# A change to a kernel

A Trainium2 kernel in raw Bass. Each change is traced through the code before it is run; then its result is given, and at the end why.

## The inputs

From the reference program:

~~~python
kernel_name = 'mk_macaron_d1_jaxref_r4_429858'
_drawn_inputs = setup_inputs
def setup_inputs(seed: int=0):
    np.random.seed(seed)
    _w = jnp.asarray
    def _L0_attn_setup():
        import jax, jax.numpy as jnp
        import numpy as np
        def _sin_rpe(Lq, d_model, dtype):
            inv_freq = 1.0 / 10000.0 ** (jnp.arange(0, d_model, 2, dtype=jnp.float32) / d_model)
            pos = jnp.arange(-(Lq - 1), Lq, dtype=jnp.float32)
            ang = pos[:, None] * inv_freq[None, :]
            emb = jnp.zeros((2 * Lq - 1, d_model), dtype=jnp.float32)
            emb = emb.at[:, 0::2].set(jnp.sin(ang)).at[:, 1::2].set(jnp.cos(ang))
            return emb.astype(dtype)
        def _rel_shift(x):
            B, H, Lq, Lr = x.shape
            xp = jnp.concatenate([jnp.zeros((B, H, Lq, 1), x.dtype), x], axis=-1)
            xp = xp.reshape(B, H, Lr + 1, Lq)
            return xp[:, :, 1:].reshape(B, H, Lq, Lr)[..., Lr - Lq:]
        key = jax.random.key(seed)
        ks = jax.random.split(key, 7)
        B, Lq, D, H = (1, 512, 256, 16)
        d_head = D // H
        s = 0.02
        return {'w': jax.random.normal(ks[0], (B, Lq, D), jnp.float32), 'Wq': jax.random.normal(ks[1], (D, D), jnp.float32) * s, 'Wk': jax.random.normal(ks[2], (D, D), jnp.float32) * s, 'Wv': jax.random.normal(ks[3], (D, D), jnp.float32) * s, 'Wr': jax.random.normal(ks[4], (D, D), jnp.float32) * s, 'u_bias': jax.random.normal(ks[5], (H, d_head), jnp.float32) * 0.02, 'v_bias': jax.random.normal(ks[6], (H, d_head), jnp.float32) * 0.02}
    _L0_attn_in = _L0_attn_setup()
    def _L0_ffn_setup():
        import jax, jax.numpy as jnp
        import numpy as np
        TOP_K = 2
        key = jax.random.key(seed)
        k1, k2, k3, k4 = jax.random.split(key, 4)
        B_, S, D = (4, 2048, 256)
        E, R = (8, 16)
        x = jax.random.normal(k1, (B_, S, D), dtype=jnp.float32)
        Wg = jax.random.normal(k2, (D, E), dtype=jnp.float32) * 0.02
        A = jax.random.normal(k3, (E, D, R), dtype=jnp.float32) * 0.02
        Bm = jax.random.normal(k4, (E, R, D), dtype=jnp.float32) * 0.02
        return {'x': x, 'Wg': Wg, 'A': A, 'B': Bm}
    _L0_ffn_in = _L0_ffn_setup()
    _d = {'L0_attn_w': _L0_attn_in['w'], 'L0_attn_Wq': _L0_attn_in['Wq'], 'L0_attn_Wk': _L0_attn_in['Wk'], 'L0_attn_Wv': _L0_attn_in['Wv'], 'L0_attn_Wr': _L0_attn_in['Wr'], 'L0_attn_u_bias': _L0_attn_in['u_bias'], 'L0_attn_v_bias': _L0_attn_in['v_bias'], 'L0_ffn_Wg': _L0_ffn_in['Wg'], 'L0_ffn_A': _L0_ffn_in['A'], 'L0_ffn_B': _L0_ffn_in['B']}
    _x0 = _d['L0_attn_w']
    _d['L0_attn_w'] = jax.random.normal(jax.random.fold_in(jax.random.key(seed), 1), (2, 2048, 256), dtype=_x0.dtype)
    del _x0
    return _d
def setup_inputs(seed=0):
    import zlib
    import numpy as np
    out = dict(_drawn_inputs(seed))
    spreads = {}
    factors = {'L0_attn_Wq': 8.0,
     'L0_attn_Wk': 8.0,
     'L0_attn_Wv': 7.583,
     'L0_attn_Wr': 8.0,
     'L0_attn_u_bias': 8.0,
     'L0_attn_v_bias': 8.0,
     'L0_ffn_Wg': 3.617,
     'L0_ffn_A': 3.114,
     'L0_ffn_B': 3.123}
    for name, (base, spread) in spreads.items():
        noise = np.random.default_rng([zlib.crc32(name.encode()), seed]).standard_normal(out[name].shape)
        drawn = base * np.exp(spread * noise) if base else spread * noise
        out[name] = jnp.asarray(drawn.astype(out[name].dtype))
    for name, factor in factors.items():
        out[name] = (out[name] * factor).astype(out[name].dtype)
    return out
~~~

## The kernel

This version passes the check below. Parts that the changes do not touch are left out, as marked.

~~~python
from contextlib import ExitStack
import concourse.bass as bass
from concourse import mybir
ALU = mybir.AluOpType
ACT = mybir.ActivationFunctionType
AX = mybir.AxisListType
F32 = mybir.dt.float32
BF16 = mybir.dt.bfloat16
U32 = mybir.dt.uint32
P = 128
Q_PARTS = (0, 0, 0, 1, 1, 2)
K_PARTS = (0, 1, 2, 0, 1, 0)
EPS = 1e-5
def build_program(nc, x, wq_t, wk_t, wv_t, wr_t, u_bias, v_bias, w_in, w_out, pos_t, ident, fold, iota, out):
    NB, L, D = x.shape
    E = iota.shape[2]
    ER = w_out.shape[0]
    R = ER // E
    H, DH = 16, D // 16
    KT = D // P
    NI = L // P
    NPOS = 2 * L
    WIN = L + P
    TG = 4
    GT = TG * P
    GB = L // GT
    NG = NB * GB
    HEADS = NB * H
    STACK = len(Q_PARTS) * DH
    VW = 32
    SCALE = float(DH) ** -0.5
    NEG = -3.0e38
    BANK = 512
    assert (P, D, DH, KT, ER) == (128, 256, 16, 2, 128)
    ctx = ExitStack()
    with ctx:
        def sb(name, shape, dt=F32):
            return ctx.enter_context(nc.sbuf_tensor(name, shape, dt))
        def sem(name):
            return ctx.enter_context(nc.semaphore(name))
        def banks(c, tag):
            return [c.enter_context(nc.psum_tensor(f"bank{i}_{tag}", [P, BANK], F32)) for i in range(8)]
        qu_parts = nc.dram_tensor("qu_parts", (3, HEADS * DH, L), BF16, kind="Internal").ap()
        qv_parts = nc.dram_tensor("qv_parts", (3, HEADS * DH, L), BF16, kind="Internal").ap()
        k_parts = nc.dram_tensor("k_parts", (3, HEADS * DH, L), BF16, kind="Internal").ap()
        pos_parts = nc.dram_tensor("pos_parts", (3, H * DH, NPOS), BF16, kind="Internal").ap()
        v_heads = nc.dram_tensor("v_heads", (HEADS, P, NI * VW), F32, kind="Internal").ap()
        x_one = nc.dram_tensor("x_one", (NB, L, D), F32, kind="Internal").ap()
        attended = nc.dram_tensor("attended", (HEADS, P, NI * DH), F32, kind="Internal").ap()
# ... lines 50 to 53 left out
        def token_tiles(ap):
            return ap.rearrange("b (n p) d -> p (b n) d", p=P)
        def by_head(ap):
            return ap.rearrange("p (h d) -> p h d", h=H)
        NORM_STEPS = 2 * TG + 1
        FFN_STEPS = NORM_STEPS + 3 * TG + 7
        LANES = 2
        NPAIR = GB // LANES
        def in_step(*lanes):
            while lanes:
                lanes = [lane for lane in lanes if next(lane, "ended") != "ended"]
        def ffn_buffers(c, bank, tag, lane):
            def s(name, shape, dt=F32):
                return c.enter_context(nc.sbuf_tensor(f"{name}_{tag}", shape, dt))
            return dict(
                bank=bank[4 * lane:4 * lane + 4],
                norm=s("normed", [P, TG, D]), norm_t=s("normed_t", [P, KT, GT]),
                stats=s("stats", [P, TG, 6]), mean_var=s("mean_var", [P, TG, 2]), rstd=s("rstd", [P, TG]),
                var=s("var", [P, TG]), root=s("root", [P, TG]),
                logits=s("logits", [P, TG, E]), top=s("top", [P, TG, 8]), top_i=s("top_i", [P, TG, 8], U32),
                top_f=s("top_f", [P, TG, 2]), diff=s("diff", [P, TG]), ex=s("ex", [P, TG]),
                den=s("den", [P, TG]), w=s("w_top", [P, 2, TG]), mask=s("mask", [P, 2, TG, E]),
                gate=s("gate", [P, TG, E]), hw=s("hw", [P, TG, ER]), hw_t=s("hw_t", [P, GT]))
        def ffn_sems(tag):
            names = ("var", "rooted", "normed", "norm_tp", "norm_t", "hidden", "diff", "exp", "gated", "gated_tp", "gated_t",
                     "ffn", "chain", "y")
            return {n: sem(f"{n}_{tag}") for n in names}
        def wait_apart(eng, semaphore, count):
            eng.wait_ge(semaphore, count)
            eng.nop(nofuse=True)
# ... lines 84 to 101 left out
        def pairs(one_bank, width):
            return one_bank[:, 0:2 * width].rearrange("p (t c) -> p t c", t=2)
        def root(act, B, S, no):
            act.wait_ge(S["var"], no)
            act.activation(B["root"][:, :], B["var"][:, :], ACT.Sqrt).then_inc(S["rooted"], 1)
# ... lines 107 to 178 left out
        def transpose_normed(pe, B, transposed):
            for kt in range(KT):
                for t in range(TG):
                    last = pe.matmul(B["bank"][kt][:, t * P:(t + 1) * P], lhsT=B["norm"][:, t, kt * P:(kt + 1) * P],
                                     rhs=ident_sb[:, :], is_transpose=True, start=True, stop=True)
                last.then_inc(transposed, 1)
# ... lines 185 to 207 left out
        with ExitStack() as c1:
            def s1(name, shape, dt=F32):
                return c1.enter_context(nc.sbuf_tensor(name, shape, dt))
# ... lines 211 to 215 left out
            NPJ = 2 * KT
            NSPLIT = 3 * KT
            NPC = NPOS // BANK
            NSTEP = NORM_STEPS + FFN_STEPS
            bank = banks(c1, "one")
            LB, LS = [], []
            for lane in range(LANES):
                tag = f"one{lane}"
                LB.append(dict(ffn_buffers(c1, bank, tag, lane), x_one=s1(f"x_one_sb{lane}", [P, TG, D]),
                               v=s1(f"v_sb{lane}", [P, H, TG, VW]), proj=s1(f"proj{lane}", [P, NPJ, BANK]),
                               part=s1(f"part{lane}", [P, NSPLIT, 3, BANK], BF16),
                               rest=s1(f"rest{lane}", [P, NSPLIT, BANK])))
                names = ("normed2", "norm2_tp", "norm2_t", "projected", "proj_out", "v_projected", "v_out",
# ... lines 229 to 236 left out
            def _(sp):
                def load_pos(c):
                    sp.dma_start(pos_sb[:, c % 2],
                                 pos_t[:, c * BANK:(c + 1) * BANK].rearrange("(k p) n -> p k n", p=P))\
                        .then_inc(pos_loaded[c % 2], 16)
                sp.dma_start(wr_sb[:, :, :], wr_t.rearrange("(k p) n -> p k n", p=P)).then_inc(w_loaded, 16)
                load_pos(0)
                load_pos(1)
                for dst, src in ((w_in_sb, w_in), (wq_sb, wq_t), (wk_sb, wk_t), (wv_sb, wv_t)):
                    sp.dma_start(dst[:, :, :], src.rearrange("(k p) n -> p k n", p=P)).then_inc(w_loaded, 16)
                for dst, src in ((w_out_sb, w_out), (ident_sb, ident), (fold_sb, fold), (iota_sb, iota)):
                    sp.dma_start(dst.ap(), src).then_inc(w_loaded, 16)
                with nc.allow_non_contiguous_dma(reason="512 biases"):
                    for i, b in enumerate((u_bias, v_bias)):
                        sp.dma_start(bias_sb[:, i, :], b.rearrange("(k p) -> p k", p=P)).then_inc(w_loaded, 16)
                for b in range(NB):
                    sp.dma_start(x_all[:, b * NI:(b + 1) * NI, :], x[b].rearrange("(n p) d -> p n d", p=P))\
                      .then_inc(x_loaded, 16)
                for S in LS:
                    for s in S["stored"] + [S["v_stored"], S["x_one_stored"]]:
                        sp.sem_inc(s, 16)
                for c in range(NPC):
                    for m, (B, S) in enumerate(zip(LB, LS)):
                        sp.wait_ge(S["part3"], c + 1)
                        sp.dma_start(pos_parts[:, m * P:(m + 1) * P,
                                               c * BANK:(c + 1) * BANK].rearrange("s r n -> r s n"),
                                     B["part"][:, 0]).then_inc(S["stored"][0], 16)
                    if c + 2 < NPC:
                        for S in LS:
                            sp.wait_ge(S["projected"], c + 1)
                        load_pos(c + 2)
                def stores(lane, b, q, n):
                    B, S = LB[lane], LS[lane]
                    sp.wait_ge(S["y"], (n + 1) * TG)
                    sp.dma_start(token_tiles(x_one)[:, bass.ds((b * GB + q) * TG, TG), :], B["x_one"][:, :, :])\
                      .then_inc(S["x_one_stored"], 16)
                    yield
                    for j in range(NSPLIT):
                        sp.wait_ge(S["part3"], n * NSPLIT + (NPC + j + 1))
                        dst = (qu_parts, qv_parts, k_parts)[j // KT]
                        rows = bass.ds(b * (H * DH) + (j % KT) * P, P)
                        sp.dma_start(dst[:, rows, bass.ds(q * GT, GT)].rearrange("s r n -> r s n"), B["part"][:, j])\
                          .then_inc(S["stored"][j], 16)
                        yield
                    sp.wait_ge(S["v_out"], (n + 1) * TG)
                    sp.dma_start(v_heads[bass.ds(b * H, H), :, bass.ds(q * (TG * VW), TG * VW)]
                                 .rearrange("h p n -> p h n"),
                                 B["v"][:, :, :, :].rearrange("p h t w -> p h (t w)")).then_inc(S["v_stored"], 16)
                with sp.Fori(0, NB) as b:
                    with sp.Fori(0, NPAIR) as pair:
                        in_step(*(stores(lane, b, pair * LANES + lane, b * NPAIR + pair) for lane in range(LANES)))
                for S in LS:
                    for j in range(NSPLIT):
                        sp.wait_ge(S["stored"][j], 16 * (1 + NB * NPAIR + (NPC if j == 0 else 0)))
                    sp.wait_ge(S["v_stored"], 16 * (1 + NB * NPAIR))
                    sp.wait_ge(S["x_one_stored"], 16 * (1 + NB * NPAIR))
            @block.tensor
            def _(pe):
                pe.wait_ge(w_loaded, 16 * 11)
                for c in range(NPC):
                    pe.wait_ge(pos_loaded[c % 2], 16 * (c // 2 + 1))
                    for m, (B, S) in enumerate(zip(LB, LS)):
                        if c:
                            pe.wait_ge(S["proj_out"], c)
                        for kt in range(KT):
                            last = pe.matmul(B["bank"][2][:, :], lhsT=wr_sb[:, kt, m * P:(m + 1) * P],
                                             rhs=pos_sb[:, c % 2, kt, :], start=(kt == 0), stop=(kt == KT - 1))
                        last.then_inc(S["projected"], 1)
                for S in LS:
                    pe.wait_ge(S["proj_out"], NPC)
                def group(lane, n):
                    B, S = LB[lane], LS[lane]
                    yield from ffn_pe(pe, B, S, n, w_in_sb, w_out_sb)
                    yield
                    pe.wait_ge(S["normed2"], n * TG + TG)
                    transpose_normed(pe, B, S["norm2_tp"])
                    yield
                    pe.wait_ge(S["norm2_t"], n * KT + KT)
                    for i in range(NPJ):
                        w_sb, m = (wq_sb, wk_sb)[i // KT], i % KT
                        for kt in range(KT):
                            last = pe.matmul(B["bank"][(2, 3, 0, 1)[i]][:, :], lhsT=w_sb[:, kt, m * P:(m + 1) * P],
                                             rhs=B["norm_t"][:, kt, :], start=(kt == 0), stop=(kt == KT - 1))
                        last.then_inc(S["projected"], 1)
                    yield
                    pe.wait_ge(S["proj_out"], n * NPJ + (NPC + KT))
                    for i in range(2):
                        for t in (2 * i, 2 * i + 1):
                            for kt in range(KT):
                                last = pe.matmul(pairs(B["bank"][2 + i], D)[:, t % 2, :],
                                                 lhsT=B["norm_t"][:, kt, t * P:(t + 1) * P],
                                                 rhs=wv_sb[:, kt, :], start=(kt == 0), stop=(kt == KT - 1))
                        last.then_inc(S["v_projected"], 1)
                    yield
                    pe.wait_ge(S["proj_out"], n * NPJ + (NPC + NPJ))
                    pe.wait_ge(S["v_out"], (n + 1) * TG)
                with pe.Fori(0, NB * NPAIR) as n:
                    in_step(*(group(lane, n) for lane in range(LANES)))
            @block.scalar
            def _(act):
                act.wait_ge(w_loaded, 16 * 11)
                for S in LS:
                    act.wait_ge(S["v_padded"], 2)
                for c in range(NPC):
                    for m, (B, S) in enumerate(zip(LB, LS)):
                        act.wait_ge(S["projected"], c + 1)
                        if c:
                            act.wait_ge(S["rest1"], c)
                        act.copy(B["proj"][:, 0, :], B["bank"][2][:, :]).then_inc(S["proj_out"], 1)
                        act.wait_ge(S["proj_out"], c + 1)
                        act.wait_ge(S["stored"][0], 16 * (c + 1))
                        act.activation(B["part"][:, 0, 0, :], B["proj"][:, 0, :], ACT.Identity, scale=-1.0, bias=0.0)\
                            .then_inc(S["part1"], 1)
                def group(lane, n):
                    B, S = LB[lane], LS[lane]
                    yield from ffn_act(act, B, S, n, 2 * n + 1)
                    yield
                    root(act, B, S, 2 * n + 2)
                    yield
                    for kt in range(KT):
                        act.wait_ge(S["norm2_tp"], n * KT + (kt + 1))
                        act.copy(B["norm_t"][:, kt, :], B["bank"][kt][:, :]).then_inc(S["norm2_t"], 1)
                    yield
                    act.wait_ge(S["rest1"], n * NSPLIT + NPC)
                    for i in range(NPJ):
                        act.wait_ge(S["projected"], n * NPJ + (NPC + i + 1))
                        act.copy(B["proj"][:, i, :], B["bank"][(2, 3, 0, 1)[i]][:, :]).then_inc(S["proj_out"], 1)
                    yield
                    for j in range(NSPLIT):
                        i = j % KT + (KT if j >= 2 * KT else 0)
                        act.wait_ge(S["proj_out"], n * NPJ + (NPC + i + 1))
                        act.wait_ge(S["stored"][j], 16 * (n + (1 + (NPC if j == 0 else 0))))
                        act.activation(B["part"][:, j, 0, :], B["proj"][:, i, :], ACT.Identity,
                                       scale=1.0 if j < 2 * KT else -1.0,
                                       bias=bias_sb[:, j // KT, i:i + 1] if j < 2 * KT else 0.0)\
                            .then_inc(S["part1"], 1)
                        yield
                    for t in range(TG):
                        act.wait_ge(S["v_projected"], 2 * n + (t // 2 + 1))
                        if t == 0:
                            act.wait_ge(S["v_stored"], 16 * (n + 1))
                        act.copy(B["v"][:, :, t, 0:DH], by_head(pairs(B["bank"][2 + t // 2], D)[:, t % 2, :]))\
                           .then_inc(S["v_out"], 1)
                with act.Fori(0, NB * NPAIR) as n:
                    in_step(*(group(lane, n) for lane in range(LANES)))
            @block.vector
            def _(dve):
                def rest_1(B, S, n, slot, i, by, op):
                    dve.wait_ge(S["part1"], n + 1)
                    dve.scalar_tensor_tensor(B["rest"][:, slot, :], B["proj"][:, i, :], by, B["part"][:, slot, 0, :],
                                             op, ALU.subtract).then_inc(S["rest1"], 1)
                dve.wait_ge(w_loaded, 16 * 11)
                for c in range(NPC):
                    for B, S in zip(LB, LS):
                        if c:
                            dve.wait_ge(S["part3"], c)
                        rest_1(B, S, c, 0, 0, -1.0, ALU.mult)
                for S in LS:
                    dve.wait_ge(S["part3"], NPC)
                dve.wait_ge(x_loaded, 16 * NB)
                def group(lane, b, q, n):
                    B, S = LB[lane], LS[lane]
                    base = n * NSTEP
                    def y_tile(t):
                        return by_head(B["x_one"][:, t, :])
                    yield from ffn_dve(dve, B, S, n, base, 2 * n + 1,
                                       lambda t: by_head(x_all[:, b * NI + q * TG + t, :]), y_tile, S["x_one_stored"])
                    yield
                    wait_apart(dve, S["y"], (n + 1) * TG)
                    yield from layer_norm(dve, B, S, base + FFN_STEPS, 2 * n + 2, y_tile, S["normed2"])
                    yield
                    for j in range(NSPLIT):
                        i = j % KT + (KT if j >= 2 * KT else 0)
                        dve.wait_ge(S["part3"], n * NSPLIT + (NPC + j - (NSPLIT - 1)))
                        rest_1(B, S, n * NSPLIT + (NPC + j), j, i,
                               bias_sb[:, j // KT, i:i + 1] if j < 2 * KT else -1.0,
                               ALU.add if j < 2 * KT else ALU.mult)
                        yield
                with dve.Fori(0, NB) as b:
                    with dve.Fori(0, NPAIR) as pair:
                        in_step(*(group(lane, b, pair * LANES + lane, b * NPAIR + pair) for lane in range(LANES)))
            @block.gpsimd
            def _(pool):
                for B, S in zip(LB, LS):
                    pool.memset(B["v"][:, :, :, DH:VW], 0.0).then_inc(S["v_padded"], 1)
                for B, S in zip(LB, LS):
                    pool.wait_ge(S["v_padded"], 1)
                    pool.memset(B["v"][:, :, :, DH:DH + 1], 1.0).then_inc(S["v_padded"], 1)
                def parts_2_and_3(B, S, n, slot):
                    wait_apart(pool, S["rest1"], n + 1)
                    pool.tensor_copy(B["part"][:, slot, 1, :], B["rest"][:, slot, :]).then_inc(S["part2"], 1)
                    pool.wait_ge(S["part2"], n + 1)
                    pool.tensor_tensor(B["part"][:, slot, 2, :], B["rest"][:, slot, :], B["part"][:, slot, 1, :],
                                       ALU.subtract).then_inc(S["part3"], 1)
                for c in range(NPC):
                    for B, S in zip(LB, LS):
                        parts_2_and_3(B, S, c, 0)
                with pool.Fori(0, NB * NPAIR) as n:
                    for j in range(NSPLIT):
                        for B, S in zip(LB, LS):
                            parts_2_and_3(B, S, n * NSPLIT + (NPC + j), j)
        with ExitStack() as c2:
            def s2(name, shape, dt=F32):
                return c2.enter_context(nc.sbuf_tensor(name, shape, dt))
            def ps2(name, width):
                return c2.enter_context(nc.psum_tensor(name, [P, width], F32))
            QUAD = 32
            MWIN = L + QUAD
            CLUSTER = 4
            MOVE_ORDER = [CLUSTER * c + i for i in range(CLUSTER) for c in range(QUAD // CLUSTER)]
            FT = 4
            SRC, DST, HALVES = 2, 3, 2
            NK, NH = L // BANK, 2
            HALF = L // NH
            TILES, GROUPS = HEADS * NI, HEADS * NI // FT
            ITEMS = FT * NK + 1
            NT = 12 * NI
            FIRST, STEPS = 4, 2
            PAIR = NB * NI
            POS_AHEAD, AC_AHEAD = 11, 2
            GQ = FT * P
            QVW = GQ + 16
            PSL = 4
            assert FIRST + STEPS * NT < TILES - 3 * NI // 2 and NT % (FT * DST) == 0 and NT % (2 * PAIR) == 0
            qu = [s2(f"qu{i}", [STACK, GQ], BF16) for i in range(2)]
            qv = [s2(f"qv{i}", [STACK, QVW], BF16) for i in range(2)]
            ks = [s2(f"ks{u}", [STACK, L], BF16) for u in range(2)]
            pos = [s2(f"pos{u}", [STACK, NPOS], BF16) for u in range(2)]
            vs = [s2(f"vs{u}", [P, NI, VW]) for u in range(2)]
            to_move = s2("to_move", [P, SRC * FT, MWIN])
            score = s2("score", [P, DST * FT, L])
            low = s2("low", [P, DST * FT, NH])
            prob_t = s2("prob_t", [P, PSL, BANK])
            acc_sb = s2("acc_sb", [P, FT * P])
            rden = s2("rden", [P, FT])
            head_out = s2("head_out", [P, 2, NI, DH])
            POS = [ps2(f"pos_bank{i}", BANK) for i in range(3)]
            AC = ps2("ac_bank", HALF)
            PT = [ps2(f"pt_bank{i}", BANK) for i in range(2)]
            ACC = ps2("acc_bank", FT * P)
            qu_loaded = [sem(f"qu_loaded{i}") for i in range(2)]
            qv_loaded = [sem(f"qv_loaded{i}") for i in range(2)]
            ks_loaded = [sem(f"ks_loaded{u}") for u in range(2)]
            pos_loaded = [sem(f"head_pos_loaded{u}") for u in range(2)]
            vs_loaded = [sem(f"vs_loaded{u}") for u in range(2)]
            output_stored = [sem(f"output_stored{u}") for u in range(2)]
            moved = [sem(f"moved{i}") for i in range(DST)]
            pos_full, pos_out = sem("pos_full"), sem("pos_out")
            ac_full, added, exped = sem("ac_full"), sem("added"), sem("exped")
            turned, weighed = sem("turned"), sem("weighed")
            copied, copied_act = sem("copied"), sem("copied_act")
            acc_out, fin_full, fin_used, inverted = sem("acc_out"), sem("fin_full"), sem("fin_used"), sem("inverted")
            block = c2.enter_context(nc.Block())
            NLOAD = 16 * len(Q_PARTS)
            def tile_steps(eng, body, past):
                for k in range(FIRST):
                    body(0, k)
                with eng.Fori(0, STEPS) as step:
                    for k in range(FIRST, FIRST + NT):
                        body(step, k)
                for k in range(FIRST, TILES - STEPS * NT + past):
                    body(STEPS, k)
            def there(step, n, per_step=NT, total=TILES):
                return not isinstance(step, int) or 0 <= step * per_step + n < total
            def group_there(step, j):
                return there(step, j, NT // FT, GROUPS)
            def head_there(step, h):
                return there(step, h, NT // NI, HEADS)
            def tile(step, k):
                return step * NT + k
            def group(step, j):
                return step * (NT // FT) + j
            def use_of_two(step, n, per_step):
                return step * (per_step // 2) + n // 2
            def wait_copied(eng, step, k, c):
                done, names = (copied_act, BY_ACT) if (k % FT, c) in BY_ACT else (copied, BY_DVE)
                eng.wait_ge(done, group(step, k // FT) * len(names) + (names.index((k % FT, c)) + 1))
            def use_of_dst(step, j):
                return step * (NT // FT // DST) + j // DST
            def slot(k):
                return k % (DST * FT)
            MADE_AT = (range(0), range(0, 6), range(6, 12), range(12, ITEMS))
            FOLD_AT = MADE_AT[1].stop
            ACT_COPIES = ((1, 3), (), (3,), (3,))
            COPIES = [(k, c) for k in range(FT) for c in range(NK)]
            BY_ACT = [(k, c) for k, c in COPIES if c in ACT_COPIES[k]]
            BY_DVE = [(k, c) for k, c in COPIES if c not in ACT_COPIES[k]]
            def fold_no(k):
                return (k - FT - 1) // FT
            def ring(m):
                return POS[(m + (m >= FOLD_AT)) % 3]
            def made_at(k, h):
                items = MADE_AT[k % FT]
                middle = (items.start + items.stop) // 2
                return range(items.start, middle) if h == 0 else range(middle, items.stop)
            @block.gpsimd
            def _(pool):
                def move(step, j):
                    wait_apart(pool, pos_out, group(step, j) * ITEMS + ITEMS)
                    if there(step, FT * (j - DST)):
                        wait_apart(pool, turned, tile(step, FT * (j - DST + 1)) * NK)
                    src, dst = j % SRC * FT, j % DST * FT
                    for s in MOVE_ORDER:
                        pool.dma_start(score[s::QUAD, dst:dst + FT, :],
                                       to_move[s::QUAD, src:src + FT, QUAD - 1 - s:QUAD - 1 - s + L])\
                            .then_inc(moved[j % DST], 16)
                for j in range(DST):
                    move(0, j)
                with pool.Fori(0, STEPS) as step:
                    for j in range(DST, DST + NT // FT):
                        move(step, j)
                for j in range(DST, GROUPS - STEPS * (NT // FT)):
                    move(STEPS, j)
            @block.sync
            def _(sp):
                def load_stacked(dst, src, order, row, lo, n, loaded):
                    for i, part in enumerate(order):
                        sp.dma_start(dst[i * DH:(i + 1) * DH, 0:n],
                                     src[part, bass.ds(row, DH), lo:lo + n]).then_inc(loaded, 16)
                def head(step, h):
                    return h % NB * H + step * (NT // PAIR) + h // NB
                def load_qu(step, j):
                    load_stacked(qu[j % 2], qu_parts, Q_PARTS, head(step, j // FT) * DH, j % FT * GQ, GQ, qu_loaded[j % 2])
                def load_qv(step, j):
                    load_stacked(qv[j % 2], qv_parts, Q_PARTS, head(step, j // FT) * DH, j % FT * GQ,
                                 GQ if j % FT == FT - 1 else QVW, qv_loaded[j % 2])
                def load_ks(step, h):
                    load_stacked(ks[h % 2], k_parts, K_PARTS, head(step, h) * DH, 0, L, ks_loaded[h % 2])
                def load_pos(step, pair, blocks):
                    for i in blocks:
                        sp.dma_start(pos[pair % 2][i * DH:(i + 1) * DH, :],
                                     pos_parts[K_PARTS[i], bass.ds((step * (NT // PAIR) + pair) * DH, DH), :])\
                            .then_inc(pos_loaded[pair % 2], 16)
                def load_vs(step, h):
                    sp.dma_start(vs[h % 2][:, :, :].rearrange("p t w -> p (t w)"),
                                 v_heads[bass.ds(head(step, h), 1), :, :].rearrange("o p n -> p (o n)"))\
                        .then_inc(vs_loaded[h % 2], 16)
                def store(step, h):
                    sp.dma_start(attended[bass.ds(head(step, h), 1), :, :].rearrange("o p n -> p (o n)"),
                                 head_out[:, h % 2].rearrange("p t d -> p (t d)")).then_inc(output_stored[h % 2], 16)
                POS_BLOCK_AT = (4, 6, 7, 8, 10, 11)
                def positions_made(step, k):
                    wait_apart(sp, pos_full, group(step, k // FT) * ITEMS + (k % FT + 1) * NK + (k % FT == FT - 1))
                def contents_made(step, k):
                    wait_apart(sp, ac_full, tile(step, k) * NH + NH)
                def body(step, k):
                    j = (k + POS_AHEAD + 5) // FT
                    if k % FT == 0 and group_there(step, j):
                        positions_made(step, k + POS_AHEAD)
                        load_qv(step, j)
                    pair = k // PAIR + 1
                    if k % PAIR in POS_BLOCK_AT and there(step, pair * PAIR):
                        if k % PAIR == POS_BLOCK_AT[0]:
                            positions_made(step, k + POS_AHEAD)
                        load_pos(step, pair, [POS_BLOCK_AT.index(k % PAIR)])
                    j = (k + AC_AHEAD + 5) // FT
                    if k % FT == 1 and group_there(step, j):
                        contents_made(step, k + AC_AHEAD)
                        load_qu(step, j)
                    h = (k + AC_AHEAD + 17) // NI
                    if k % NI == 13 and head_there(step, h):
                        contents_made(step, k + AC_AHEAD)
                        load_ks(step, h)
                    h = k // NI + 1
                    if k % NI == 0 and k and head_there(step, h):
                        wait_apart(sp, weighed, tile(step, k) * NK)
                        load_vs(step, h)
                    h = (k - 3) // NI - 1
                    if k % NI == 3 and head_there(step, h):
                        wait_apart(sp, fin_used, group(step, (h + 1) * FT))
                        store(step, h)
                for u in range(2):
                    sp.sem_inc(output_stored[u], 16)
                load_pos(0, 0, range(len(K_PARTS)))
                load_qv(0, 0)
                load_qv(0, 1)
                load_ks(0, 0)
                load_qu(0, 0)
                load_vs(0, 0)
                load_qu(0, 1)
                load_ks(0, 1)
                load_vs(0, 1)
                for j in (2, 3):
                    positions_made(0, FT * (j - 1) - 1)
                    load_qv(0, j)
                tile_steps(sp, body, 4)
                for u in range(2):
                    sp.wait_ge(output_stored[u], 16 * (HEADS // 2) + 16)
            @block.tensor
            def _(pe):
                def quads(dst, col, step, k, first, width):
                    u, i = k // PAIR % 2, k % NI
                    for row in range(0, P, QUAD):
                        moves = P - QUAD - row
                        split = min(max((i + 1) * P - moves - first, 0), width)
                        at = (NI - 1 - i) * P + moves + first
                        for lo, hi, ahead in ((0, split, 0), (split, width, 1)):
                            if hi > lo:
                                q0 = i % FT * P + row + ahead
                                last = pe.matmul(dst[row:row + QUAD, col + lo:col + hi],
                                                 lhsT=qv[k // FT % 2][:, q0:q0 + QUAD],
                                                 rhs=pos[u][:, at + lo:at + hi], start=True, stop=True)
                    return last
                def positions(step, j, m):
                    number = group(step, j) * ITEMS + m
                    k, c = j * FT + m // NK, m % NK
                    if m == 0:
                        pe.wait_ge(qv_loaded[j % 2], use_of_two(step, j, NT // FT) * NLOAD + NLOAD)
                    if m == 0 and k % PAIR == 0:
                        pe.wait_ge(pos_loaded[k // PAIR % 2], use_of_two(step, k // PAIR, NT // PAIR) * NLOAD + NLOAD)
                    if m == FOLD_AT + 2:
                        i = j - POS_AHEAD // FT - 2
                        if group_there(step, i):
                            pe.wait_ge(fin_used, group(step, i) + 1)
                    elif m == FOLD_AT or m == FOLD_AT + 1:
                        pe.wait_ge(pos_out, number - 1)
                    elif j or m > 2 or not isinstance(step, int):
                        pe.wait_ge(pos_out, number - 2)
                    if m < ITEMS - 1:
                        last = quads(ring(m), 0, step, k, c * BANK, BANK)
                    else:
                        for f in range(FT):
                            last = quads(ring(m), f * QUAD, step, j * FT + f, L, QUAD)
                    last.then_inc(pos_full, 1)
                def fold(step, k):
                    j = fold_no(k)
                    pe.wait_ge(acc_out, group(step, j) + 1)
                    if there(step, k + POS_AHEAD):
                        pe.wait_ge(pos_out, group(step, (k + POS_AHEAD) // FT) * ITEMS + (FOLD_AT - 2))
                    else:
                        pe.wait_ge(pos_out, GROUPS * ITEMS)
                        pe.wait_ge(fin_used, group(step, j))
                    for f in range(FT):
                        last = pe.matmul(POS[FOLD_AT % 3][:, f * VW:(f + 1) * VW],
                                         lhsT=acc_sb[:, f * P:(f + 1) * P], rhs=fold_sb[:, :], start=True, stop=True)
                    last.then_inc(fin_full, 1)
                def content(step, k, h):
                    u, i = k // NI % 2, k % NI
                    if h == 0 and k % FT == 0:
                        pe.wait_ge(qu_loaded[k // FT % 2], use_of_two(step, k // FT, NT // FT) * NLOAD + NLOAD)
                    if h == 0 and k % NI == 0:
                        pe.wait_ge(ks_loaded[u], use_of_two(step, k // NI, NT // NI) * NLOAD + NLOAD)
                    if k or h:
                        pe.wait_ge(added, tile(step, k) * NH + h)
                    for c in range(HALF // BANK):
                        first = h * HALF + c * BANK
                        last = pe.matmul(AC[:, c * BANK:(c + 1) * BANK],
                                         lhsT=qu[k // FT % 2][:, i % FT * P:(i % FT + 1) * P],
                                         rhs=ks[u][:, first:first + BANK], start=True, stop=True)
                    last.then_inc(ac_full, 1)
                def turn(step, k, c):
                    if c % 2 == 0:
                        pe.wait_ge(exped, tile(step, k) * NH + (c // 2 + 1))
                    if c > 1:
                        wait_copied(pe, step, k, c - 2)
                    elif there(step, k - 1):
                        wait_copied(pe, step, k - 1, c + 2)
                    for t in range(4):
                        last = pe.matmul(PT[c % 2][:, t * P:(t + 1) * P],
                                         lhsT=score[:, slot(k), c * BANK + t * P:c * BANK + (t + 1) * P],
                                         rhs=ident_sb[:, :], is_transpose=True, start=True, stop=True)
                    last.then_inc(turned, 1)
                def weigh(step, k, c):
                    f = k % FT
                    if c == 0 and k % NI == 0:
                        pe.wait_ge(vs_loaded[k // NI % 2], use_of_two(step, k // NI, NT // NI) * 16 + 16)
                    if c == 0 and f == 0 and there(step, k - FT):
                        pe.wait_ge(acc_out, group(step, k // FT))
                    wait_copied(pe, step, k, c)
                    for t in range(4):
                        last = pe.matmul(ACC[t * VW:(t + 1) * VW, f * P:(f + 1) * P],
                                         lhsT=vs[k // NI % 2][:, 4 * c + t, :], rhs=prob_t[:, c, t * P:(t + 1) * P],
                                         start=(c == 0), stop=(c == NK - 1))
                    last.then_inc(weighed, 1)
                def body(step, k):
                    n = k + POS_AHEAD
                    for h in range(2):
                        if there(step, k):
                            turn(step, k, 2 * h)
                            turn(step, k, 2 * h + 1)
                        weighs = k - 1 + h
                        if there(step, weighs):
                            weigh(step, weighs, 2 - 2 * h)
                            weigh(step, weighs, 3 - 2 * h)
                        if there(step, n):
                            for m in made_at(k, h):
                                positions(step, n // FT, m)
                        if h and k % FT == 1 and group_there(step, fold_no(k)):
                            fold(step, k)
                        if there(step, k + AC_AHEAD + h):
                            content(step, k + AC_AHEAD + h, 1 - h)
                for j in range((POS_AHEAD + 1) // FT):
                    for m in range(ITEMS):
                        positions(0, j, m)
                for k in range(AC_AHEAD):
                    for h in range(NH):
                        content(0, k, h)
                content(0, AC_AHEAD, 0)
                tile_steps(pe, body, 2)
            @block.scalar
            def _(act):
                act.sem_inc(fin_full, 1)
                def take(step, j, m):
                    if m == 0 and group_there(step, j - SRC):
                        act.wait_ge(moved[(j - SRC) % DST], use_of_dst(step, j - SRC) * (16 * QUAD) + 16 * QUAD)
                    act.wait_ge(pos_full, group(step, j) * ITEMS + (m + 1))
                    at, f, c = j % SRC * FT, m // NK, m % NK
                    if m < ITEMS - 1:
                        act.copy(to_move[:, at + f, c * BANK:(c + 1) * BANK], ring(m)[:, :]).then_inc(pos_out, 1)
                    else:
                        act.copy(to_move[:, at:at + FT, L:MWIN],
                                 ring(m)[:, 0:FT * QUAD].rearrange("p (f w) -> p f w", w=QUAD)).then_inc(pos_out, 1)
                def exponential(step, k, h):
                    if h == 0:
                        act.wait_ge(added, tile(step, k) * NH + NH)
                    cols = score[:, slot(k), h * HALF:(h + 1) * HALF]
                    act.activation(cols, cols, ACT.Exp, bias=low[:, slot(k), NH - 1:NH], scale=-1.0)\
                        .then_inc(exped, 1)
                def copy(step, k, c):
                    act.wait_ge(turned, tile(step, k) * NK + (c + 1))
                    if there(step, k - 1):
                        act.wait_ge(weighed, tile(step, k - 1) * NK + (c + 1))
                    act.copy(prob_t[:, c, :], PT[c % 2][:, :]).then_inc(copied_act, 1)
                def sums_out(step, k):
                    j = (k - FT) // FT
                    act.wait_ge(weighed, tile(step, k) * NK)
                    act.wait_ge(fin_full, group(step, j) + 1)
                    act.copy(acc_sb[:, :], ACC[:, :]).then_inc(acc_out, 1)
                def body(step, k):
                    n = k + POS_AHEAD
                    if there(step, k + 1):
                        exponential(step, k + 1, 0)
                    if k % FT == 0 and group_there(step, k // FT - 1):
                        sums_out(step, k)
                    for h in range(2):
                        if there(step, n):
                            for m in made_at(k, h):
                                take(step, n // FT, m)
                        if h == 0 and there(step, k) and 1 in ACT_COPIES[k % FT]:
                            copy(step, k, 1)
                        if h == 0 and there(step, k + 1):
                            exponential(step, k + 1, 1)
                        if h == 0 and there(step, k) and NK - 1 in ACT_COPIES[k % FT]:
                            copy(step, k, NK - 1)
                for j in range((POS_AHEAD + 1) // FT):
                    for m in range(ITEMS):
                        take(0, j, m)
                for h in range(NH):
                    exponential(0, 0, h)
                tile_steps(act, body, 1)
            @block.vector
            def _(dve):
                def add(step, k, h):
                    if h == 0 and k % FT == 0:
                        dve.wait_ge(moved[k // FT % DST], use_of_dst(step, k // FT) * (16 * QUAD) + 16 * QUAD)
                    if h:
                        dve.wait_ge(added, tile(step, k) * NH + h)
                    wait_apart(dve, ac_full, tile(step, k) * NH + (h + 1))
                    cols = score[:, slot(k), h * HALF:(h + 1) * HALF]
                    dve.tensor_tensor_reduce(cols, AC[:, :], cols, SCALE,
                                             low[:, slot(k), h - 1:h] if h else -NEG, ALU.add, ALU.min,
                                             low[:, slot(k), h:h + 1]).then_inc(added, 1)
                def copy(step, k, c):
                    dve.wait_ge(turned, tile(step, k) * NK + (c + 1))
                    if there(step, k - 1):
                        dve.wait_ge(weighed, tile(step, k - 1) * NK + (c + 1))
                    dve.tensor_copy(prob_t[:, c, :], PT[c % 2][:, :]).then_inc(copied, 1)
                def finish(step, k):
                    j, h = (k - FT - 2) // FT, (k - FT - 2) // NI
                    dve.wait_ge(fin_full, group(step, j) + 2)
                    fin = POS[FOLD_AT % 3][:, 0:FT * VW].rearrange("p (f w) -> p f w", w=VW)
                    dve.reciprocal(rden[:, :], fin[:, :, DH]).then_inc(inverted, 1)
                    if j % FT == 0:
                        dve.wait_ge(output_stored[h % 2], use_of_two(step, h, NT // NI) * 16 + 16)
                    dve.wait_ge(inverted, group(step, j) + 1)
                    dve.tensor_tensor(head_out[:, h % 2, j % FT * FT:j % FT * FT + FT, :], fin[:, :, 0:DH],
                                      rden[:, :].rearrange("p (f o) -> p f o", o=1).to_broadcast([P, FT, DH]),
                                      ALU.mult).then_inc(fin_used, 1)
                def body(step, k):
                    n = k + AC_AHEAD
                    if there(step, n):
                        add(step, n, 0)
                    if k % FT == 2 and group_there(step, (k - FT - 2) // FT):
                        finish(step, k)
                    for h in range(NH):
                        if h and there(step, n):
                            add(step, n, 1)
                        for c in (2 * h, 2 * h + 1):
                            if there(step, k) and c not in ACT_COPIES[k % FT]:
                                copy(step, k, c)
                for k in range(AC_AHEAD):
                    for h in range(NH):
                        add(0, k, h)
                tile_steps(dve, body, 3)
        with ExitStack() as c3:
            def s3(name, shape):
                return c3.enter_context(nc.sbuf_tensor(name, shape, F32))
            bank = banks(c3, "two")
            LB = [dict(ffn_buffers(c3, bank, f"two{lane}", lane), y=s3(f"y_sb{lane}", [P, TG, D])) for lane in range(LANES)]
            LS = [dict(ffn_sems(f"two{lane}"), y_stored=sem(f"y_stored{lane}")) for lane in range(LANES)]
            w_in_sb, w_out_sb = s3("w_in_sb2", [P, KT, E + ER]), s3("w_out_sb2", [P, D])
            x_all = s3("x_one_all", [P, NB * NI, D])
            attended_sb = s3("attended_sb", [P, HEADS, NI, DH])
            x_loaded, w_loaded2 = sem("x_one_loaded"), sem("w_loaded2")
            block = c3.enter_context(nc.Block())
            @block.sync
            def _(sp):
                for b in range(NB):
                    sp.dma_start(x_all[:, b * NI:(b + 1) * NI, :], token_tiles(x_one)[:, b * NI:(b + 1) * NI, :])\
                      .then_inc(x_loaded, 16)
                    sp.dma_start(attended_sb[:, b * H:(b + 1) * H].rearrange("p h t d -> p h (t d)"),
                                 attended[b * H:(b + 1) * H].rearrange("h p n -> p h n")).then_inc(x_loaded, 16)
                sp.dma_start(w_in_sb[:, :, :], w_in.rearrange("(k p) n -> p k n", p=P)).then_inc(w_loaded2, 16)
                sp.dma_start(w_out_sb[:, :], w_out).then_inc(w_loaded2, 16)
                for S in LS:
                    sp.sem_inc(S["y_stored"], 16)
                with sp.Fori(0, NB * NPAIR) as n:
                    for lane, (B, S) in enumerate(zip(LB, LS)):
                        sp.wait_ge(S["y"], (n + 1) * TG)
                        sp.dma_start(token_tiles(out)[:, bass.ds((n * LANES + lane) * TG, TG), :], B["y"][:, :, :])\
                          .then_inc(S["y_stored"], 16)
                for S in LS:
                    sp.wait_ge(S["y_stored"], 16 * (NB * NPAIR + 1))
            @block.tensor
            def _(pe):
                pe.wait_ge(w_loaded2, 16 * 2)
                with pe.Fori(0, NB * NPAIR) as n:
                    in_step(*(ffn_pe(pe, B, S, n, w_in_sb, w_out_sb) for B, S in zip(LB, LS)))
            @block.scalar
            def _(act):
                with act.Fori(0, NB * NPAIR) as n:
                    in_step(*(ffn_act(act, B, S, n, n + 1) for B, S in zip(LB, LS)))
            @block.vector
            def _(dve):
                dve.wait_ge(x_loaded, 16 * 2 * NB)
                def group(lane, b, q, n):
                    B, S = LB[lane], LS[lane]
                    base = n * (FFN_STEPS + TG) + TG
                    def x_tile(t):
                        return by_head(x_all[:, b * NI + q * TG + t, :])
                    for t in range(TG):
                        dve.tensor_tensor(x_tile(t), x_tile(t), attended_sb[:, bass.ds(b * H, H), q * TG + t, :],
                                          ALU.add).then_inc(S["chain"], 1)
                    yield
                    wait_apart(dve, S["chain"], base)
                    yield from ffn_dve(dve, B, S, n, base, n + 1, x_tile, lambda t: by_head(B["y"][:, t, :]),
                                       S["y_stored"])
                with dve.Fori(0, NB) as b:
                    with dve.Fori(0, NPAIR) as pair:
                        in_step(*(group(lane, b, pair * LANES + lane, b * NPAIR + pair) for lane in range(LANES)))
def position_table(length, width):
    import numpy as np
    power = 10000.0 ** (np.arange(0, width, 2) / width)
    inv_freq = np.float32(1.0) / power.astype(np.float32)
    angle = np.arange(-(length - 1), length, dtype=np.float32)[:, None] * inv_freq[None, :]
    table = np.zeros((2 * length - 1, width), np.float32)
    table[:, 0::2], table[:, 1::2] = np.sin(angle), np.cos(angle)
    rows = np.concatenate([table[length - 1:], np.zeros((1, width), np.float32), table[:length - 1]])
    return np.ascontiguousarray(rows.T)
def kernel(**inputs):
# ... lines 897 to 904 left out
    fold = np.tile(np.eye(32, dtype=np.float32), (4, 1))
# ... lines 906 to 917 left out
    args = {n: nc.dram_tensor(n, a.shape, mybir.dt.from_np(a.dtype), kind="ExternalInput").ap()
            for n, a in arrays.items()}
    out = nc.dram_tensor("out", x.shape, F32, kind="ExternalOutput").ap()
# ... lines 921 to 924 left out
~~~

## The check

Each version is built for the chip and then run in the instruction-level simulator with its race detector on. The run must end, and the outputs must be finite and agree with the reference within bounds. A version can fail by a data race, a semaphore race, a deadlock, NaN or inf, wrong values, a read of memory that it has not written, or a refusal by the build. The simulator fills memory that was never written with NaN and refuses most reads of bytes that still belong to an earlier tile. The race detector takes semaphore waits and drains, with what follows from them, as order. Queue order serves between TensorE's matmuls and transposes, except in the row-tile case below; on another engine it does not order a compute instruction's write after an earlier compute instruction's read, whatever the distance. It also counts as data races, when nothing orders them, two engines on one PSUM bank and 32-partition quadrant, reads included; two matmuls from different row tiles of one tiling mode into one bank and quadrant; and two Pool instructions in which different Q7 cores both read or both write the same 16 partitions, the cores being counted from each operand's start partition. A wait on an engine's compute instruction covers its earlier compute instructions. Most reads of SBUF or PSUM bytes last written under another tensor's name are refused, padding included.

## Change 1, to the kernel above

~~~diff
--- before.py
+++ after.py
@@ -549,8 +549,9 @@
                     move(STEPS, j)
             @block.sync
             def _(sp):
-                def load_stacked(dst, src, order, row, lo, n, loaded):
-                    for i, part in enumerate(order):
+                def load_stacked(dst, src, order, row, lo, n, loaded, blocks=range(len(Q_PARTS))):
+                    for i in blocks:
+                        part = order[i]
                         sp.dma_start(dst[i * DH:(i + 1) * DH, 0:n],
                                      src[part, bass.ds(row, DH), lo:lo + n]).then_inc(loaded, 16)
                 def head(step, h):
@@ -560,8 +561,8 @@
                 def load_qv(step, j):
                     load_stacked(qv[j % 2], qv_parts, Q_PARTS, head(step, j // FT) * DH, j % FT * GQ,
                                  GQ if j % FT == FT - 1 else QVW, qv_loaded[j % 2])
-                def load_ks(step, h):
-                    load_stacked(ks[h % 2], k_parts, K_PARTS, head(step, h) * DH, 0, L, ks_loaded[h % 2])
+                def load_ks(step, h, blocks):
+                    load_stacked(ks[h % 2], k_parts, K_PARTS, head(step, h) * DH, 0, L, ks_loaded[h % 2], blocks)
                 def load_pos(step, pair, blocks):
                     for i in blocks:
                         sp.dma_start(pos[pair % 2][i * DH:(i + 1) * DH, :],
@@ -575,6 +576,7 @@
                     sp.dma_start(attended[bass.ds(head(step, h), 1), :, :].rearrange("o p n -> p (o n)"),
                                  head_out[:, h % 2].rearrange("p t d -> p (t d)")).then_inc(output_stored[h % 2], 16)
                 POS_BLOCK_AT = (4, 6, 7, 8, 10, 11)
+                KS_FIRST, KS_BLOCK_AT, VS_AT = 13, (0, 1, 2, 3, 5, 6), 9
                 def positions_made(step, k):
                     wait_apart(sp, pos_full, group(step, k // FT) * ITEMS + (k % FT + 1) * NK + (k % FT == FT - 1))
                 def contents_made(step, k):
@@ -593,12 +595,14 @@
                     if k % FT == 1 and group_there(step, j):
                         contents_made(step, k + AC_AHEAD)
                         load_qu(step, j)
-                    h = (k + AC_AHEAD + 17) // NI
-                    if k % NI == 13 and head_there(step, h):
-                        contents_made(step, k + AC_AHEAD)
-                        load_ks(step, h)
+                    at = (k + NI - KS_FIRST) % NI
+                    h = (k + NI - KS_FIRST) // NI + 1
+                    if at in KS_BLOCK_AT and h > 1 and head_there(step, h):
+                        if at == 0:
+                            contents_made(step, k + AC_AHEAD)
+                        load_ks(step, h, [KS_BLOCK_AT.index(at)])
                     h = k // NI + 1
-                    if k % NI == 0 and k and head_there(step, h):
+                    if k % NI == VS_AT and k > NI and head_there(step, h):
                         wait_apart(sp, weighed, tile(step, k) * NK)
                         load_vs(step, h)
                     h = (k - 3) // NI - 1
@@ -610,11 +614,11 @@
                 load_pos(0, 0, range(len(K_PARTS)))
                 load_qv(0, 0)
                 load_qv(0, 1)
-                load_ks(0, 0)
+                load_ks(0, 0, range(len(K_PARTS)))
                 load_qu(0, 0)
                 load_vs(0, 0)
                 load_qu(0, 1)
-                load_ks(0, 1)
+                load_ks(0, 1, range(len(K_PARTS)))
                 load_vs(0, 1)
                 for j in (2, 3):
                     positions_made(0, FT * (j - 1) - 1)
~~~

### Trace

1. The diff, in order.
 - `load_stacked` gains `blocks` and takes `part = order[i]`. It touches qu, qv, ks and their `*_loaded` semaphores.
 - `load_ks(step, h, blocks)` passes `blocks` on. It touches `ks[h % 2]` and `ks_loaded[h % 2]`.
 - Constants `KS_FIRST, KS_BLOCK_AT, VS_AT = 13, (0, 1, 2, 3, 5, 6), 9` are added.
 - In `body`, the ks load is spread over several tiles, and the vs load moves from `k % NI == 0 and k` to `k % NI == VS_AT and k > NI`. It touches ks, vs, `ks_loaded`, `vs_loaded`, and the waits on `ac_full` and `weighed`.
 - The prologue calls to `load_ks` get the full range.

2. Sizes. NB = 2, L = 2048 and H = 16 give NI = 16, HEADS = 32, TILES = 512, GROUPS = 128, NK = 4. NT = 12 * 16 = 192, STEPS = 2, PAIR = 32. `tile_steps(sp, body, 4)` runs body(0, 0..3), then a hardware loop over steps 0 and 1 with k = 4..195, then body(2, 4..131). The global tile is step * 192 + k, and one step spans 12 heads.

3. `load_stacked` with the default `blocks`: `range(len(Q_PARTS))` is 0..5, and `order[i]` equals what `enumerate` gave. The qu and qv loads are therefore unchanged: six DMAs, 96 on the semaphore. The prologue ks loads are six DMAs each as well. Destinations `dst[i * DH:(i + 1) * DH, 0:n]` keep their partitions and bytes, so no new operand form appears.

4. Does the spread ks load cover every block of every head once? `at = (k + 3) % 16` and `h = (k + 3) // 16 + 1`.
 - First trip: k = 13 gives at 0, h 2; k = 14, 15, 16 give at 1, 2, 3; k = 17 gives at 4, which is skipped; k = 18, 19 give at 5, 6. Indices 0..5 of head 2 are each issued once.
 - Start: k = 0, 2, 3 give at 3, 5, 6 with h = 1, stopped by `h > 1`. That is right, since head 1 is in the prologue.
 - End of a step: k = 189 gives at 0, h = 192 // 16 + 1 = 13; k = 190, 191, 192, 194, 195 finish it, and 195 is the last k of the loop body.
 - The next step begins at k = 4, at 7, so no block is split off. Steps load heads 2..13 and 14..25, and step 2 loads h = 2..7, heads 26..31. `head_there(2, 8)` is false because 24 + 8 = 32. The coverage closes.

5. Can a later ks block overwrite live data? Block 0 waits `contents_made(step, k + AC_AHEAD)`; at k = 13 this is `ac_full` for tile 15, the last tile that reads head 0 from ks[0]. Blocks 1 to 5 are issued later on the same SP stream, after that wait. Head 2 is first read by `content` for tile 32, which waits `ks_loaded[0]` at 1 * 96 + 96 = 192. All twelve increments on ks_loaded[0] are needed to reach it. The next increments on ks_loaded[0] come from head 4, behind `ac_full` of tile 47, so no foreign increment can fill the count. The Trainium skill's DMA page says only the full increment means the data landed, and the wait asks for it.

6. Is the later ks issue in time? At SP k = 19 the last block goes out. Waits before it include `positions_made` of tile 27 at k = 16 (TensorE makes it in body 16) and `contents_made` of tile 19 at k = 17 (TensorE makes it by body 17). TensorE first needs head 2 in body 30. No cycle arises there.

7. The vs load, reuse side. At k = 25, h = 25 // 16 + 1 = 2, the wait is `weighed` at 25 * 4 = 100, so tiles 0..24 are weighed. Head 0's readers of vs[0] are tiles 0..15, all covered. Head 2 is first weighed at tile 32, and tile 24 ends in TensorE body 25, so a load there is both safe and timely.

8. The vs load, coverage side. Does every head get one? The old test hit k = 16, 32, ..., 192 inside the loop body: h = 2..13, twelve heads per step. The new test hits k = 25, 41, ..., 185: h = 2..12, eleven heads. The next candidate, k = 201, lies beyond the last k of 195; the values 192..195 are 0..3 modulo 16.
 The head that k = 201 would have served corresponds to k = 9 of the following step, with h = 9 // 16 + 1 = 1. In that step `k > NI` reads 9 > 16, false, and the test looks at the Python value of k alone, not at `step`. The load is not emitted.
 In step 0 the skip is right, since `load_vs(0, 1)` is in the prologue. In step 1 relative head 1 is global head 13, and in step 2 it is global head 25. Neither is loaded by any line.

9. The reader of head 13. `weigh` at step 1, k = 16 (tile 208) executes
 `pe.wait_ge(vs_loaded[k // NI % 2], use_of_two(step, k // NI, NT // NI) * 16 + 16)`.
 The index is 1, and `use_of_two` gives 1 * 6 + 0 = 6, so the value awaited is 112. Loads into vs[1] before that point are heads 1, 3, 5, 7, 9, 11: six loads, 96.

10. Could a later load lift `vs_loaded[1]` to 112, giving wrong data instead of a stop? The next load to vs[1] is head 15, at step 1, k = 41. Before it in the SP stream stands k = 25 of step 1, which waits `weighed` at (192 + 25) * 4 = 868. With TensorE held at tile 208, chunks weighed are at most 208 * 4 = 832, plus none of tile 208: the wait stands at its c = 2 or c = 0 entry. The order of chunks in `body` is (0, 1) for the tile at h = 1, then (2, 3) in the next body, so the c = 0 wait comes first and nothing of tile 208 is counted. SP cannot pass 868 and TensorE cannot pass 112. The cycle is closed, with no third engine incrementing `vs_loaded`.

11. Anything met earlier? For head 12, vs[0] is awaited at step 0, k = 192 with 6 * 16 + 16 = 112; heads 0, 2, ..., 12 are seven loads, the last at k = 185, so it passes. At k = 41 the new `weighed` wait precedes the pos blocks at 42 and 43, while positions for tile 64 start in TensorE body 53, so that passes too. The store at k % 16 == 3 and its `fin_used` wait are untouched. No earlier race shows.

12. Forecast. The ks spreading holds. The vs rule drops one head at each step boundary, and the first dropped one, global head 13, is met on every schedule: TensorE waits for `vs_loaded[1]` at 112 with 96 present, while SP waits for `weighed` at 868. The run should stop without finishing.

Verdict before the run: it deadlocks (chance of passing: 2 in 100).

### Result

The version deadlocked.

~~~text
DeadlockException: Deadlock detected!
simulate(): machine quiescent with 6 timeline(s) still parked — deadlock:
  Core 0: SP waits for PE, PE waits for SP.
  The program has branches, so an instruction said to be still to come may never run.
  Core 0: SP is stuck at I-5022 (EventSemaphore, just before kernel.py:555): ac_full (Sem189) is 422 and must be >= 424. PE I-8492 (Matmult, kernel.py:687) adds 1 on each pass of its loop, and PE is stuck in that loop at I-9810; 626 more instructions would add to it.
  Core 0: PE is stuck at I-9810 (EventSemaphore, just before kernel.py:711): vs_loaded1 (Sem181) is 96 and must be >= 112. SP I-5340 (DMACopy, kernel.py:572) adds 16 on each pass of its loop, and SP is stuck in that loop at I-5022; 7 more instructions would add to it.
  Core 0: PL is stuck at I-1653 (EventSemaphore, just before kernel.py:540): pos_out (Sem188) is 935 and must be >= 952. ACT I-38387 (TensorCopy, kernel.py:749) adds 1 on each pass of its loop, and ACT is stuck in that loop at I-38829; 1291 more instructions would add to it.
  Core 0: ACT is stuck at I-38829 (TensorCopy, kernel.py:749): pos_full (Sem187) is 935 and must be >= 936. PE I-8588 (Matmult, kernel.py:640) adds 1 on each pass of its loop, and PE is stuck in that loop at I-9810; 1291 more instructions would add to it.
  Core 0: DVE is stuck at I-47749 (EventSemaphore, just before kernel.py:800): ac_full (Sem189) is 422 and must be >= 423. PE I-8492 (Matmult, kernel.py:687) adds 1 on each pass of its loop, and PE is stuck in that loop at I-9810; 626 more instructions would add to it.
~~~

## Trying a fix

Step 8 found the fault: `k > NI` drops global head 13. TensorE has `vs_loaded1` at 96, needing 112, as step 9 says. SP stops earlier than step 10's 868: its 424 is `ac_full` for tile 211, at step 1, k = 17.

~~~diff
--- before.py
+++ after.py
@@ -603,5 +603,5 @@
                         load_ks(step, h, [KS_BLOCK_AT.index(at)])
                     h = k // NI + 1
-                    if k % NI == VS_AT and k > NI and head_there(step, h):
+                    if k % NI == VS_AT and head_there(step, h):
                         wait_apart(sp, weighed, tile(step, k) * NK)
                         load_vs(step, h)
@@ -620,5 +620,4 @@
                 load_qu(0, 1)
                 load_ks(0, 1, range(len(K_PARTS)))
-                load_vs(0, 1)
                 for j in (2, 3):
                     positions_made(0, FT * (j - 1) - 1)
~~~

Each full step now loads relative heads 1 to 12 at k = 9 to 185, and the last loads 1 to 7, so with head 0 all 32 are loaded once. Dropping the prologue's head 1 keeps the counts. Its load waits for 36 on `weighed`, reached in TensorE body 9, before body 16 needs it. In later steps the `weighed` wait at k = 9 covers the old readers. The ks blocks cover each head once; a hidden ordering fault is the remaining risk. Chance of passing: 93 in 100.

The patched version passed the check.

The run confirms that the patched version finishes with values in bounds; it was not run on a chip. The patch cures the fault: each trip loads twelve heads, and both hunks were tested only together. The moved vs load and the spread ks load stay. Given up is head 1's early prologue load, which now waits for `weighed` at 36. The code shows no second place to mend.

## Why change 1 failed

A load in a hardware loop that brings one head must fire once for each head a trip uses, and a guard on the unrolled k holds in every trip; this comes from the code's counts. Before, the load at k = 192 was the twelfth of each trip, and `and k` excluded only the prologue's k = 0. The Trainium skill's page on hangs names unsatisfiable semaphore waits as a cause, so a chip would hang too (not run).

The trace in hindsight. The forecast of a deadlock was right, and steps 8 and 9 decided it.

Step 12 misplaces SP: "while SP waits for `weighed` at 868" is false. SP stops earlier, at the `contents_made` wait of k = 17 in step 1. Step 10 passes over that wait too, though its conclusion holds, since the load of head 15 is not reached. Its "c = 2 or c = 0 entry" should be c = 0 alone, the only chunk at which `weigh` waits for `vs_loaded`.

Step 6 slips twice without effect. "TensorE makes it in body 16" should be body 15, since `made_at` gives no items when k % 4 is 0. "TensorE first needs head 2 in body 30" should be body 29, where `content(step, 32, 0)` runs at h = 1.

To carry over. When a load inside a hardware loop is moved to another unrolled index, count its firings per trip against the uses per trip, and check whether a guard meant for the prologue tests the unrolled index alone and so also holds in later trips.
